# A change to a kernel

A Trainium2 kernel in raw Bass. Each change is traced through the code before it is run; then its result is given, and at the end why.

## The inputs

From the reference program:

~~~python
kernel_name = 'mk_dlrm_tower_d1_rec_r8_3c10ce'
~~~

The reference program's inputs, by name, type and shape:

~~~text
dense_ctx: float32 [2048, 16]
ids: int32 [2048, 39]
tbl_0: float32 [1000, 64]
tbl_1: float32 [12500, 64]
tbl_2: float32 [125000, 64]
tbl_3: float32 [12500, 64]
tbl_4: float32 [1000, 64]
tbl_5: float32 [1250, 64]
tbl_6: float32 [1250, 64]
tbl_7: float32 [125000, 64]
tbl_8: float32 [1250, 64]
tbl_9: float32 [12500, 64]
tbl_10: float32 [125000, 64]
tbl_11: float32 [1000, 64]
tbl_12: float32 [12500, 64]
tbl_13: float32 [12500, 64]
tbl_14: float32 [12500, 64]
tbl_15: float32 [1000, 64]
tbl_16: float32 [1250, 64]
tbl_17: float32 [1000, 64]
tbl_18: float32 [1000, 64]
tbl_19: float32 [12500, 64]
tbl_20: float32 [1000, 64]
tbl_21: float32 [1000, 64]
tbl_22: float32 [12500, 64]
tbl_23: float32 [1000, 64]
tbl_24: float32 [1000, 64]
tbl_25: float32 [1250, 64]
tbl_26: float32 [1000, 64]
tbl_27: float32 [1250, 64]
tbl_28: float32 [1000, 64]
tbl_29: float32 [1250, 64]
tbl_30: float32 [1000, 64]
tbl_31: float32 [1000, 64]
tbl_32: float32 [1000, 64]
tbl_33: float32 [1000, 64]
tbl_34: float32 [1250, 64]
tbl_35: float32 [1000, 64]
tbl_36: float32 [1000, 64]
tbl_37: float32 [1000, 64]
tbl_38: float32 [1000, 64]
W_top1: float32 [757, 512]
b_top1: float32 [512]
W_top2: float32 [512, 256]
b_top2: float32 [256]
W_top3: float32 [256, 1]
~~~

## The kernel

This version passes the check below. Lines that stand in the diff are not repeated here, as marked.

~~~python
import concourse.bass as bass
from concourse import mybir
from contextlib import ExitStack
VOCABS = [1000, 12500, 125000, 12500, 1000, 1250, 1250, 125000, 1250, 12500, 125000, 1000, 12500,
          12500, 12500, 1000, 1250, 1000, 1000, 12500, 1000, 1000, 12500, 1000, 1000, 1250, 1000,
          1250, 1000, 1250, 1000, 1000, 1000, 1000, 1250, 1000, 1000, 1000, 1000]
BATCH = 2048
DIM = 64
P = 128
NF = len(VOCABS)
NPAIR = NF * (NF - 1) // 2
NDENSE = 16
H1, H2 = 512, 256
R = 32
KINDS = [dict(vocab=1000, q=32, fpg=4), dict(vocab=1250, q=40, fpg=3)]
A_FIELDS = [f for f, v in enumerate(VOCABS) if v == 1000]
B_FIELDS = [f for f, v in enumerate(VOCABS) if v == 1250]
SMALL = A_FIELDS + B_FIELDS
NS = len(SMALL)
GROUPS = []
for fields, kind in ((A_FIELDS, KINDS[0]), (B_FIELDS, KINDS[1])):
    for first in range(0, len(fields), kind["fpg"]):
        n = min(kind["fpg"], len(fields) - first)
        GROUPS.append((kind["q"], n, len(fields) * 0 + first + (0 if kind is KINDS[0] else len(A_FIELDS)),
                       n * kind["q"]))
NG = len(GROUPS)
NGA = sum(g[0] == 32 for g in GROUPS)
MEDIUM = [f for f, v in enumerate(VOCABS) if v == 12500]
MR, MQ = 100, 125
DENSE_MEDIUM = MEDIUM[:1]
GATHERED = MEDIUM[1:] + [f for f, v in enumerate(VOCABS) if v == 125000]
NGAT = len(GATHERED)
ORDER = SMALL + DENSE_MEDIUM + GATHERED
NL = NS + 1
POS = {f: i for i, f in enumerate(ORDER)}
TILES = BATCH // P
# ... lines 37 to 48 stand in the diff
          c_field, c_part, c_pow2, c_onehot, c_select, c_ident, y_out):
    fp32, bf16, fp16, i32 = mybir.dt.float32, mybir.dt.bfloat16, mybir.dt.float16, mybir.dt.int32
    u32 = mybir.dt.uint32
    ALU = mybir.AluOpType
    ACT = mybir.ActivationFunctionType
    AX = mybir.AxisListType
    ctx = ExitStack()
    with ctx:
        def sb(name, shape, dt):
            return ctx.enter_context(nc.sbuf_tensor(name, shape, dt))
        def sem(name):
            return ctx.enter_context(nc.semaphore(name))
        ids_s = sb("ids_s", [P, TILES, NF], i32)
        ids_f = sb("ids_f", [NL, BATCH], i32)
# ... lines 63 to 69 stand in the diff
        mrows = sb("mrows", [MQ, MR * DIM], fp32)
        sums = sb("sums", [P, NG * R + MR], fp32)
# ... lines 72 to 87 stand in the diff
        s_parts = sb("s_parts", [SK, CHUNK], bf16)
        rowv = sb("rowv", [P, 2, CHUNK], fp32)
        z = sb("z", [P, KC - 1, CHUNK], fp32)
        zlast = sb("zlast", [LAST_K, BATCH], fp32)
        w1_s = sb("w1_s", [P, KC, H1], fp32)
        w2_s = sb("w2_s", [P, H1 // P, H2], fp32)
        w3_s = sb("w3_s", [P, H2 // P], fp32)
        b1_s = sb("b1_s", [P, H1 // P], fp32)
        b2_s = sb("b2_s", [P, H2 // P], fp32)
        h1_s = sb("h1_s", [P, H1 // P, CHUNK], fp32)
# ... lines 98 to 105 stand in the diff
        ld_part = sem("ld_part")
        ld_pow2 = sem("ld_pow2")
        ld_onehot = sem("ld_onehot")
        ld_select = sem("ld_select")
        ld_ident = sem("ld_ident")
        ld_rows = [sem(f"ld_rows{g}") for g in range(NG)]
        ld_mrows = [sem(f"ld_mrows{i}") for i in range(2)]
        ld_w = sem("ld_w")
        ld_dense = sem("ld_dense")
        quot_clear = sem("quot_clear")
        sums_clear = sem("sums_clear")
        prep = sem("prep")
        quot_ready = sem("quot_ready")
        bcast_ready = sem("bcast_ready")
        hot_ready = sem("hot_ready")
        mhot_ready = sem("mhot_ready")
        blocks_ready = sem("blocks_ready")
        looked_mm = sem("looked_mm")
# ... lines 124 to 135 stand in the diff
        cut_b_ready = sem("cut_b_ready")
        parts_ready = sem("parts_ready")
        select_ready = sem("select_ready")
        rowv_ready = sem("rowv_ready")
        z_ready = sem("z_ready")
        h1_ready = sem("h1_ready")
        h1_relu = sem("h1_relu")
        h2_ready = sem("h2_ready")
        h2_relu = sem("h2_relu")
        y_ready = sem("y_ready")
        y_copied = sem("y_copied")
# ... lines 147 to 153 stand in the diff
        def _(sp):
            nc.sync.sem_inc(y_stored, 16)
            sp.dma_start(ids_f[:, :], ids_field).then_inc(ld_ids, 16)
# ... lines 157 to 172 stand in the diff
        def _(pool):
            pool.wait_ge(ld_ids_s, 16)
            with nc.gpsimd.Fori(0, CHUNKS // SLOTS) as it:
                for s in range(SLOTS):
                    pool.wait_ge(grows_used[s], it + 1)
                    nc.gpsimd.tensor_copy(
                        index[:, s, :, :], ids_s[:, bass.ds(it * (SLOTS * TPC) + s * TPC, TPC), NL:NF]
                    ).then_inc(index_ready, 1)
                    pool.wait_ge(index_ready, s + 1)
                    for t in range(TPC):
                        for j in range(NGAT):
                            nc.gpsimd.indirect_dma_start(
                                out=grows[:, s, t, j, :], out_offset=None, in_=gathered[j],
                                in_offset=bass.IndirectOffsetOnAxis(ap=index[:, s, t, j:j + 1].bitcast(u32), axis=0),
                            ).then_inc(gathered_in[s], 16)
                nc.gpsimd.sem_clear(index_ready)
# ... lines 189 to 240 stand in the diff
            def link(ins):
                chain[0] += 1
                ins.then_inc(prep, 1)
                dve.wait_ge(prep, chain[0])
# ... lines 245 to 376 stand in the diff
                        pe.wait_ge(hot_ready, b * NG + 1)
                    elif g >= 7:
                        pe.wait_ge(hot_ready, b * NG + g - 5)
                    nc.tensor.matmul(ps[0:used, g % 7, :], onehot_w[:, g, 0:used], quot[:, bass.ds(b * 512, 512)],
                                     start=True, stop=True).then_inc(bcast_ready, 1)
                pe.wait_ge(mhot_ready, b + 1)
                nc.tensor.matmul(ps[0:MQ, 7, :], onehot_w[:, NG, 0:MQ], quot[:, bass.ds(b * 512, 512)],
                                 start=True, stop=True).then_inc(bcast_ready, 1)
# ... lines 385 to 457 stand in the diff
    import concourse.bacc as bacc
    from concourse.bass_utils import run_bass_kernel_spmd
    f32 = np.float32
    arrays = {}
    ids = np.ascontiguousarray(inputs["ids"])[:, ORDER]
    arrays["ids_sample"] = np.ascontiguousarray(ids.reshape(TILES, P, NF).transpose(1, 0, 2))
    arrays["ids_field"] = np.ascontiguousarray(ids[:, :NL].T)
    def filled(f, rows):
        table = np.asarray(inputs[f"tbl_{f}"])
        return np.concatenate([table, table[:rows - table.shape[0]]]).reshape(-1, R * DIM)
    arrays["rows_a"] = np.concatenate([filled(f, 32 * R) for f in A_FIELDS]).reshape(NGA, P, R * DIM)
    arrays["rows_b"] = np.concatenate([filled(f, 40 * R) for f in B_FIELDS])
    arrays["medium"] = np.asarray(inputs[f"tbl_{DENSE_MEDIUM[0]}"]).reshape(MQ, MR * DIM)
    for j, f in enumerate(GATHERED):
        arrays[f"gathered_{j}"] = np.asarray(inputs[f"tbl_{f}"])
    arrays["dense_t"] = np.ascontiguousarray(np.asarray(inputs["dense_ctx"]).T)
    arrays["w1"] = np.asarray(inputs["W_top1"])
    arrays["b1"] = np.ascontiguousarray(np.asarray(inputs["b_top1"]).reshape(H1 // P, P).T)
    arrays["w2"] = np.asarray(inputs["W_top2"])
    arrays["b2"] = np.ascontiguousarray(np.asarray(inputs["b_top2"]).reshape(H2 // P, P).T)
    arrays["w3"] = np.ascontiguousarray(np.asarray(inputs["W_top3"]).reshape(H2 // P, P).T)
    c_field = np.zeros((NL, 2), f32)
    c_field[:, 0], c_field[:, 1] = (R - 1) / 2, 1 / R
    c_field[NS:, 0], c_field[NS:, 1] = (MR - 1) / 2, 1 / MR
    part = np.arange(P)
    c_part = np.zeros((P, 12), f32)
    c_part[:, 0] = part
    for k in range(4):
        c_part[:, 1 + k] = part // 32 == k
    for k in range(3):
# ... lines 488 to 501 stand in the diff
    for n, (i, j) in enumerate(zip(rows, cols)):
        c_select[:, POS[i], 0, n] = 1
        c_select[:, POS[j], 1, n] = 1
    arrays["c_field"], arrays["c_part"], arrays["c_pow2"], arrays["c_onehot"] = c_field, c_part, c_pow2, c_onehot
    arrays["c_select"] = c_select.reshape(SK, 2, KC * P).astype(ml_dtypes.bfloat16)
    arrays["c_ident"] = np.eye(P, dtype=f32)
    nc = bacc.Bacc("TRN2", target_bir_lowering=False, num_devices=1)
    ap = {n: nc.dram_tensor(n, a.shape, mybir.dt.from_np(a.dtype), kind="ExternalInput").ap() for n, a in arrays.items()}
    y = nc.dram_tensor("y_out", (1, BATCH), mybir.dt.float32, kind="ExternalOutput").ap()
    tower(nc, ap["ids_sample"], ap["ids_field"], ap["rows_a"], ap["rows_b"], ap["medium"],
          [ap[f"gathered_{j}"] for j in range(NGAT)], ap["dense_t"], ap["w1"], ap["b1"], ap["w2"], ap["b2"],
          ap["w3"], ap["c_field"], ap["c_part"], ap["c_pow2"], ap["c_onehot"], ap["c_select"], ap["c_ident"], y)
    r = run_bass_kernel_spmd(nc, [arrays], core_ids=[0])
    return r.results[0]["y_out"].reshape(BATCH, 1)
~~~

## The check

Each version is built for the chip and then run in the instruction-level simulator with its race detector on. The run must end, and the outputs must be finite and agree with the reference within bounds. A version can fail by a data race, a semaphore race, a deadlock, NaN or inf, wrong values, a read of memory that it has not written, or a refusal by the build. The simulator fills memory that was never written with NaN and refuses most reads of bytes that still belong to an earlier tile.

## Change 1, to the kernel above

~~~diff
--- before.py
+++ after.py
@@ -37,12 +37,13 @@
 CHUNK = 256
 TPC = CHUNK // P
 CHUNKS = BATCH // CHUNK
-SLOTS = 4
+SLOTS = 2
 RING = 4
 KC = (NPAIR + NDENSE + P - 1) // P
 LAST_PAIRS = NPAIR - (KC - 1) * P
 LAST_K = LAST_PAIRS + NDENSE
 PARTS = 3
+QK = 64 + NS
 SK = PARTS * NF
 ROUND = 12582912.0
 def tower(nc, ids_sample, ids_field, rows_a, rows_b, medium, gathered, dense_t, w1, b1, w2, b2, w3,
@@ -63,7 +64,7 @@
         field_c = sb("field_c", [NL, 2], fp32)
         part_c = sb("part_c", [P, 12], fp32)
         pow2 = sb("pow2", [P, 7], i32)
-        onehot_w = sb("onehot_w", [65, NG + 1, P], fp16)
+        onehot_w = sb("onehot_w", [QK, NG + 1, P], fp16)
         select_w = sb("select_w", [SK, 2, KC * P], bf16)
         ident = sb("ident", [P, P], fp32)
         rows = sb("rows", [P, RING, R * DIM], fp32)
@@ -72,16 +73,16 @@
         rest = sb("rest", [P, NG * R + MR], fp32)
         sum_parts = sb("sum_parts", [P, PARTS, NG * R + MR], bf16)
         blocks = sb("blocks", [P, PARTS, NG, P], bf16)
-        quot = sb("quot", [65, BATCH], fp16)
+        quot = sb("quot", [QK, BATCH], fp16)
         hot = sb("hot", [P, NG + 1, BATCH], bf16)
         mquot = sb("mquot", [P, 2, TILES], fp32)
         mlow = sb("mlow", [P, TILES], i32)
-        bits = sb("bits", [P, 2, 2, NS, 5], i32)
-        mbits = sb("mbits", [P, 2, 2, 7], i32)
-        looked = sb("looked", [P, TILES, NL], fp32)
+        bits = sb("bits", [P, NS, 5], i32)
+        mbits = sb("mbits", [P, 7], i32)
         index = sb("index", [P, SLOTS, TPC, NGAT], i32)
         grows = sb("grows", [P, SLOTS, TPC, NGAT, DIM], fp32)
         s_all = sb("s_all", [P, TPC, PARTS, NF], fp32)
+        gsums = sb("gsums", [P, TPC, NGAT], fp32)
         cut_a = sb("cut_a", [SK, CHUNK], bf16)
         rest_a = sb("rest_a", [SK, CHUNK], fp32)
         cut_b = sb("cut_b", [SK, CHUNK], bf16)
@@ -98,8 +99,10 @@
         h2_s = sb("h2_s", [P, H2 // P, CHUNK], fp32)
         y_s = sb("y_s", [1, CHUNK], fp32)
         ps = ctx.enter_context(nc.psum_tensor("ps", [P, 8, 512], fp32))
-        X = [ps[:, 4 * s:4 * s + 4, :].rearrange("p (t b) n -> p t (b n)", t=2) for s in range(2)]
-        B_ROW, B_COL, B_SUM, B_H2 = 4, 5, 6, 7
+        X = ps[:, 0:2, :].rearrange("p b n -> p (b n)")
+        B_H1, B_ROW, B_COL, B_SUM, B_H2 = 2, 4, 5, 6, 7
+        def h1_ps(m):
+            return ps[:, B_H1 + m // 2, m % 2 * CHUNK:(m % 2 + 1) * CHUNK]
         ld_ids = sem("ld_ids")
         ld_ids_s = sem("ld_ids_s")
         ld_field = sem("ld_field")
@@ -124,12 +127,12 @@
         bits_ready = sem("bits_ready")
         small_step = sem("small_step")
         medium_step = sem("medium_step")
-        looked_ready = [sem(f"looked_ready{u}") for u in range(2)]
+        picked = sem("picked")
         index_ready = sem("index_ready")
         gathered_in = [sem(f"gathered_in{s}") for s in range(SLOTS)]
         grows_used = [sem(f"grows_used{s}") for s in range(SLOTS)]
         rows_used = sem("rows_used")
-        s_ready = sem("s_ready")
+        sums_in = sem("sums_in")
         st_ready = sem("st_ready")
         cut_a_ready = sem("cut_a_ready")
         rest_a_ready = sem("rest_a_ready")
@@ -147,7 +150,7 @@
         y_stored = sem("y_stored")
         NW = 7
         QB = BATCH // 512
-        PAIRS = TILES // 2
+        M1, M2 = H1 // P, H2 // P
         NZ = (KC + 1) // 2
         block = ctx.enter_context(nc.Block())
         @block.sync
@@ -157,16 +160,33 @@
             sp.dma_start(field_c[:, :], c_field).then_inc(ld_field, 16)
             sp.dma_start(onehot_w[:, :, :], c_onehot).then_inc(ld_onehot, 16)
             sp.dma_start(part_c[:, :], c_part).then_inc(ld_part, 16)
-            for g, (q, n, first, used) in enumerate(GROUPS):
-                src = rows_a[g, :, :] if q == 32 else rows_b[(first - len(A_FIELDS)) * q:(first - len(A_FIELDS) + n) * q, :]
+            def load_group(g):
+                q, n, first, used = GROUPS[g]
+                at = (first - len(A_FIELDS)) * q
+                src = rows_a[g, :, :] if g < NGA else rows_b[at:at + used, :]
                 if g >= RING:
                     sp.wait_ge(rows_used, g - RING + 1)
                 sp.dma_start(rows[0:used, g % RING, :], src).then_inc(ld_rows[g], 16)
+            for g in range(RING):
+                load_group(g)
             half = MR // 2 * DIM
             for i in range(2):
-                sp.dma_start(mrows[:, i * half:(i + 1) * half], medium[:, i * half:(i + 1) * half]).then_inc(ld_mrows[i], 16)
+                sp.dma_start(mrows[:, i * half:(i + 1) * half],
+                             medium[:, i * half:(i + 1) * half]).then_inc(ld_mrows[i], 16)
+            for g in range(RING, NG):
+                load_group(g)
+            sp.dma_start(ident[:, :], c_ident).then_inc(ld_ident, 16)
+            sp.dma_start(select_w[:, :, :], c_select).then_inc(ld_select, 16)
+            sp.dma_start(zlast[LAST_PAIRS:LAST_K, :], dense_t).then_inc(ld_w, 16)
+            sp.dma_start(b1_s[:, :], b1).then_inc(ld_w, 16)
+            sp.dma_start(b2_s[:, :], b2).then_inc(ld_w, 16)
+            sp.dma_start(w3_s[:, :], w3).then_inc(ld_w, 16)
+            sp.dma_start(w1_s[:, 0:KC - 1, :],
+                         w1[0:(KC - 1) * P, :].rearrange("(c p) n -> p c n", p=P)).then_inc(ld_w, 16)
+            sp.dma_start(w1_s[0:LAST_K, KC - 1, :], w1[(KC - 1) * P:NPAIR + NDENSE, :]).then_inc(ld_w, 16)
+            sp.dma_start(w2_s[:, :, :], w2.rearrange("(c p) n -> p c n", p=P)).then_inc(ld_w, 16)
             with nc.sync.Fori(0, CHUNKS) as c:
-                sp.wait_ge(y_copied, c + 2)
+                sp.wait_ge(y_copied, c + 1)
                 sp.dma_start(y_out[:, bass.ds(c * CHUNK, CHUNK)], y_s[:, :]).then_inc(y_stored, 16)
             sp.wait_ge(y_stored, 16 * CHUNKS + 16)
         @block.gpsimd
@@ -189,52 +209,53 @@
         @block.scalar
         def _(act):
             nc.scalar.sem_inc(hot_ready, 1)
-            nc.scalar.sem_inc(y_copied, 1)
             act.dma_start(ids_s[:, :, :], ids_sample).then_inc(ld_ids_s, 16)
             act.dma_start(pow2[:, :], c_pow2).then_inc(ld_pow2, 16)
-            act.dma_start(ident[:, :], c_ident).then_inc(ld_ident, 16)
-            act.dma_start(select_w[:, :, :], c_select).then_inc(ld_select, 16)
-            act.dma_start(w1_s[:, 0:KC - 1, :], w1[0:(KC - 1) * P, :].rearrange("(c p) n -> p c n", p=P)).then_inc(ld_w, 16)
-            act.dma_start(w1_s[0:LAST_K, KC - 1, :], w1[(KC - 1) * P:NPAIR + NDENSE, :]).then_inc(ld_w, 16)
-            act.dma_start(w2_s[:, :, :], w2.rearrange("(c p) n -> p c n", p=P)).then_inc(ld_w, 16)
-            act.dma_start(w3_s[:, :], w3).then_inc(ld_w, 16)
-            act.dma_start(b1_s[:, :], b1).then_inc(ld_w, 16)
-            act.dma_start(b2_s[:, :], b2).then_inc(ld_w, 16)
-            act.dma_start(zlast[LAST_PAIRS:LAST_K, :], dense_t).then_inc(ld_w, 16)
+            act.wait_ge(ld_part, 16)
             with nc.scalar.Fori(0, QB) as b:
                 for g, (q, n, first, used) in enumerate(GROUPS):
                     act.wait_ge(bcast_ready, b * (NG + 1) + g + 1)
-                    nc.scalar.activation(hot[0:used, g, bass.ds(b * 512, 512)], ps[0:used, g % 7, :],
-                                         ACT.Relu).then_inc(hot_ready, 1)
+                    nc.scalar.activation(hot[0:used, g, bass.ds(b * 512, 512)], ps[0:used, g % 7, :], ACT.Relu,
+                                         bias=part_c[0:used, 10:11] if g < NGA else part_c[0:used, 11:12]
+                                         ).then_inc(hot_ready, 1)
             act.wait_ge(ld_w, 16 * NW)
-            with nc.scalar.Fori(0, CHUNKS) as c:
-                act.wait_ge(st_ready, c + 2)
+            def cut(c):
+                act.wait_ge(st_ready, c + 1)
                 nc.scalar.activation(cut_a[:, :], ps[0:SK, B_SUM, 0:CHUNK], ACT.Copy).then_inc(cut_a_ready, 1)
                 act.wait_ge(rest_a_ready, c + 1)
                 nc.scalar.activation(cut_b[:, :], rest_a[:, :], ACT.Copy).then_inc(cut_b_ready, 1)
-                for k in range(NZ):
-                    act.wait_ge(select_ready, c * NZ + k + 1)
-                    if k > 0:
-                        act.wait_ge(z_ready, c * NZ + k)
-                    if k < NZ - 1:
-                        nc.scalar.activation(rowv[:, :, :], ps[:, B_ROW, :].rearrange("p (a n) -> p a n", a=2),
-                                             ACT.Copy).then_inc(rowv_ready, 2)
-                    else:
-                        nc.scalar.activation(rowv[:, 0, :], ps[:, B_ROW, 0:CHUNK], ACT.Copy).then_inc(rowv_ready, 1)
-                        nc.scalar.activation(rowv[0:LAST_PAIRS, 1, :], ps[0:LAST_PAIRS, B_ROW, CHUNK:],
-                                             ACT.Copy).then_inc(rowv_ready, 1)
-                for m in range(H1 // P):
-                    act.wait_ge(h1_ready, c * (H1 // P) + m + 1)
-                    nc.scalar.activation(h1_s[:, m, :], ps[:, m, 0:CHUNK], ACT.Relu,
-                                         bias=b1_s[:, m:m + 1]).then_inc(h1_relu, 1)
-                for m in range(H2 // P):
-                    act.wait_ge(h2_ready, c * (H2 // P) + m + 1)
-                    nc.scalar.activation(h2_s[:, m, :], ps[:, B_H2 if m == 0 else B_COL, 0:CHUNK], ACT.Relu,
+            def row_factor(c, k):
+                act.wait_ge(select_ready, c * NZ + k + 1)
+                if k < NZ - 1:
+                    nc.scalar.activation(rowv[:, :, :], ps[:, B_ROW, :].rearrange("p (a n) -> p a n", a=2),
+                                         ACT.Copy).then_inc(rowv_ready, 1)
+                else:
+                    nc.scalar.activation(rowv[:, 0, :], ps[:, B_ROW, 0:CHUNK], ACT.Copy)
+                    nc.scalar.activation(rowv[0:LAST_PAIRS, 1, :], ps[0:LAST_PAIRS, B_ROW, CHUNK:],
+                                         ACT.Copy).then_inc(rowv_ready, 1)
+            def layers(c, last):
+                row_factor(c, 1)
+                row_factor(c, 2)
+                for m in range(M1):
+                    if m % 2 == 0:
+                        act.wait_ge(h1_ready, c * (M1 // 2) + m // 2 + 1)
+                    nc.scalar.activation(h1_s[:, m, :], h1_ps(m), ACT.Relu, bias=b1_s[:, m:m + 1]).then_inc(h1_relu, 1)
+                if not last:
+                    cut(c + 1)
+                act.wait_ge(h2_ready, c + 1)
+                for m in range(M2):
+                    nc.scalar.activation(h2_s[:, m, :], ps[:, B_H2, m * CHUNK:(m + 1) * CHUNK], ACT.Relu,
                                          bias=b2_s[:, m:m + 1]).then_inc(h2_relu, 1)
+                if not last:
+                    row_factor(c + 1, 0)
                 act.wait_ge(y_ready, c + 1)
                 act.wait_ge(y_stored, (c + 1) * 16)
-                nc.scalar.activation(y_s[:, :], ps[0:1, B_ROW, 0:CHUNK],
-                                     ACT.Copy).then_inc(y_copied, 1)
+                nc.scalar.activation(y_s[:, :], ps[0:1, B_SUM, CHUNK:2 * CHUNK], ACT.Copy).then_inc(y_copied, 1)
+            cut(0)
+            row_factor(0, 0)
+            with nc.scalar.Fori(0, CHUNKS - 1) as c:
+                layers(c, False)
+            layers(CHUNKS - 1, True)
         @block.vector
         def _(dve):
             chain = [0]
@@ -245,132 +266,144 @@
             nc.vector.sem_inc(mhot_ready, 1)
             for s in range(SLOTS):
                 nc.vector.sem_inc(grows_used[s], 1)
-            for u in range(2):
-                nc.vector.sem_inc(looked_ready[u], 1)
             nc.vector.memset(quot[:, :].bitcast(fp32), 0.0).then_inc(quot_clear, 1)
             nc.vector.memset(sums[:, :], 0.0).then_inc(sums_clear, 1)
             dve.wait_ge(quot_clear, 1)
-            nc.vector.memset(quot[64:65, :], 1.0).then_inc(quot_ready, 1)
             dve.wait_ge(ld_ids, 16)
             dve.wait_ge(ld_field, 16)
             link(nc.vector.tensor_scalar(ids_f[:, :].bitcast(fp32), ids_f[:, :], field_c[:, 0:1], field_c[:, 1:2],
                                          ALU.subtract, ALU.mult))
             link(nc.vector.tensor_scalar(quot[0:NL, :], ids_f[:, :].bitcast(fp32), ROUND, ROUND, ALU.add, ALU.subtract))
-            nc.vector.tensor_tensor(quot[32:32 + NS, :], quot[0:NS, :], quot[0:NS, :], ALU.mult).then_inc(quot_ready, 1)
+            nc.vector.tensor_tensor(quot[64:QK, :], quot[0:NS, :], quot[0:NS, :], ALU.mult).then_inc(quot_ready, 1)
+            dve.wait_ge(ld_part, 16)
+            def one_hot_medium(b):
+                dve.wait_ge(bcast_ready, (b + 1) * (NG + 1))
+                nc.vector.tensor_scalar(hot[0:MQ, NG, b * 512:(b + 1) * 512], ps[0:MQ, 7, :], part_c[0:MQ, 0:1],
+                                        None, ALU.is_equal).then_inc(mhot_ready, 1)
+            def sum_group(g):
+                used = GROUPS[g][3]
+                dve.wait_ge(ld_rows[g], 16)
+                nc.vector.tensor_reduce(sums[0:used, g * R:(g + 1) * R],
+                                        rows[0:used, g % RING, :].rearrange("p (r d) -> p r d", d=DIM), AX.X,
+                                        ALU.add).then_inc(rows_used, 1)
+            dve.wait_ge(sums_clear, 1)
+            for g in range(RING):
+                sum_group(g)
+                if g:
+                    one_hot_medium(g - 1)
             dve.wait_ge(ld_ids_s, 16)
             mid = ids_s[:, :, NS]
             link(nc.vector.tensor_scalar(mquot[:, 0, :], mid, (MR - 1) / 2, 1.0 / MR, ALU.subtract, ALU.mult))
             link(nc.vector.tensor_scalar(mquot[:, 1, :], mquot[:, 0, :], ROUND, ROUND, ALU.add, ALU.subtract))
             link(nc.vector.scalar_tensor_tensor(out=mlow[:, :], in0=mquot[:, 1, :], scalar=-float(MR), in1=mid,
                                                 op0=ALU.mult, op1=ALU.add))
-            dve.wait_ge(ld_part, 16)
-            def one_hot_medium(b):
-                dve.wait_ge(bcast_ready, (b + 1) * (NG + 1))
-                nc.vector.tensor_scalar(hot[0:MQ, NG, b * 512:(b + 1) * 512], ps[0:MQ, 7, :], part_c[0:MQ, 0:1],
-                                        None, ALU.is_equal).then_inc(mhot_ready, 1)
-            dve.wait_ge(sums_clear, 1)
-            for g, (q, n, first, used) in enumerate(GROUPS):
-                dve.wait_ge(ld_rows[g], 16)
-                ins = nc.vector.tensor_reduce(sums[0:used, g * R:(g + 1) * R],
-                                              rows[0:used, g % RING, :].rearrange("p (r d) -> p r d", d=DIM), AX.X, ALU.add).then_inc(rows_used, 1)
-                if g % 2:
-                    one_hot_medium(g // 2)
             for i in range(2):
                 dve.wait_ge(ld_mrows[i], 16)
                 h = MR // 2
-                ins = nc.vector.tensor_reduce(
+                nc.vector.tensor_reduce(
                     sums[0:MQ, NG * R + i * h:NG * R + (i + 1) * h],
-                    mrows[:, i * h * DIM:(i + 1) * h * DIM].rearrange("p (r d) -> p r d", d=DIM), AX.X, ALU.add)
-            link(ins)
+                    mrows[:, i * h * DIM:(i + 1) * h * DIM].rearrange("p (r d) -> p r d", d=DIM), AX.X,
+                    ALU.add)
+            for g in range(RING, NG):
+                sum_group(g)
+                if g == RING:
+                    one_hot_medium(3)
+            dve.wait_ge(rows_used, NG)
             link(nc.vector.tensor_copy(sum_parts[:, 0, :], sums[:, :]))
             link(nc.vector.tensor_tensor(rest[:, :], sums[:, :], sum_parts[:, 0, :], ALU.subtract))
             link(nc.vector.tensor_copy(sum_parts[:, 1, :], rest[:, :]))
             link(nc.vector.tensor_tensor(sum_parts[:, 2, :], rest[:, :], sum_parts[:, 1, :], ALU.subtract))
             small = sum_parts[:, :, 0:NG * R].rearrange("p a (g r) -> p a g r", r=R)
             for f in range(4):
-                ins = nc.vector.tensor_scalar(blocks[:, :, 0:NGA, f * R:(f + 1) * R], small[:, :, 0:NGA, :],
-                                              part_c[:, 1 + f:2 + f], None, ALU.mult)
+                nc.vector.tensor_scalar(blocks[:, :, 0:NGA, f * R:(f + 1) * R], small[:, :, 0:NGA, :],
+                                        part_c[:, 1 + f:2 + f], None, ALU.mult)
             for f in range(3):
                 ins = nc.vector.tensor_scalar(blocks[:, :, NGA:NG, f * R:(f + 1) * R], small[:, :, NGA:NG, :],
                                               part_c[:, 5 + f:6 + f], None, ALU.mult)
             ins.then_inc(blocks_ready, 1)
             dve.wait_ge(ld_pow2, 16)
-            with nc.vector.Fori(0, PAIRS // 2) as i:
-                for u in range(2):
-                    nc.vector.tensor_tensor(
-                        bits[:, u, :, :, :],
-                        ids_s[:, bass.ds(i * 4 + 2 * u, 2), 0:NS].unsqueeze(3).broadcast_to([P, 2, NS, 5]),
-                        pow2[:, 0:5].unsqueeze(1).unsqueeze(1).broadcast_to([P, 2, NS, 5]),
-                        ALU.bitwise_and).then_inc(bits_ready, 1)
-                    dve.wait_ge(looked_mm, i * 2 + u + 1)
-                    nc.vector.tensor_tensor(
-                        mbits[:, u, :, :],
-                        mlow[:, bass.ds(i * 4 + 2 * u, 2)].unsqueeze(2).broadcast_to([P, 2, 7]),
-                        pow2[:, :].unsqueeze(1).broadcast_to([P, 2, 7]),
-                        ALU.bitwise_and).then_inc(bits_ready, 1)
-                    dve.wait_ge(bits_ready, 2 * u + 2)
-                    x = X[u][:, :, 0:NS * R].rearrange("p t (f r) -> p t f r", r=R)
-                    xm = X[u][:, :, NS * R:NS * R + MR]
-                    for step in range(7):
-                        k = 64 >> step
-                        n = min(k, MR - k)
+            x_small = X[:, 0:NS * R].rearrange("p (f r) -> p f r", r=R)
+            x_mid = X[:, NS * R:NS * R + MR]
+            def pick(c, t):
+                tile = c * TPC + t
+                nc.vector.tensor_tensor(
+                    bits[:, :, :], ids_s[:, bass.ds(tile, 1), 0:NS].rearrange("p t f -> p (t f)").unsqueeze(2).broadcast_to([P, NS, 5]),
+                    pow2[:, 0:5].unsqueeze(1).broadcast_to([P, NS, 5]), ALU.bitwise_and).then_inc(bits_ready, 1)
+                dve.wait_ge(looked_mm, tile + 1)
+                nc.vector.tensor_tensor(mbits[:, :], mlow[:, bass.ds(tile, 1)].broadcast_to([P, 7]), pow2[:, :],
+                                        ALU.bitwise_and).then_inc(bits_ready, 1)
+                dve.wait_ge(bits_ready, 2)
+                for step in range(7):
+                    k = 64 >> step
+                    n = min(k, MR - k)
+                    if step > 0:
+                        dve.wait_ge(medium_step, step)
+                    nc.vector.copy_predicated(x_mid[:, 0:n], mbits[:, 6 - step:7 - step].broadcast_to([P, n]),
+                                              x_mid[:, k:k + n]).then_inc(medium_step, 1)
+                    if step < 5:
+                        k = 16 >> step
                         if step > 0:
-                            dve.wait_ge(medium_step, u * 7 + step)
+                            dve.wait_ge(small_step, step)
                         nc.vector.copy_predicated(
-                            xm[:, :, 0:n], mbits[:, u, :, 6 - step:7 - step].broadcast_to([P, 2, n]),
-                            xm[:, :, k:k + n]).then_inc(medium_step, 1)
-                        if step < 5:
-                            k = 16 >> step
-                            if step > 0:
-                                dve.wait_ge(small_step, u * 5 + step)
-                            nc.vector.copy_predicated(
-                                x[:, :, :, 0:k], bits[:, u, :, :, 4 - step:5 - step].broadcast_to([P, 2, NS, k]),
-                                x[:, :, :, k:2 * k]).then_inc(small_step, 1)
-                    dve.wait_ge(small_step, u * 5 + 5)
-                    nc.vector.tensor_copy(looked[:, bass.ds(i * 4 + 2 * u, 2), 0:NS],
-                                          x[:, :, :, 0]).then_inc(looked_ready[u], 1)
-                    dve.wait_ge(medium_step, u * 7 + 7)
-                    nc.vector.tensor_copy(looked[:, bass.ds(i * 4 + 2 * u, 2), NS:NL],
-                                          xm[:, :, 0:1]).then_inc(looked_ready[u], 1)
+                            x_small[:, :, 0:k], bits[:, :, 4 - step:5 - step].broadcast_to([P, NS, k]),
+                            x_small[:, :, k:2 * k]).then_inc(small_step, 1)
+                dve.wait_ge(small_step, 5)
+                nc.vector.tensor_copy(s_all[:, t, :, 0:NS], x_small[:, :, 0].unsqueeze(1).broadcast_to([P, PARTS, NS]))
+                dve.wait_ge(medium_step, 7)
+                nc.vector.tensor_copy(s_all[:, t, :, NS:NL], x_mid[:, 0:1].unsqueeze(1).broadcast_to([P, PARTS, 1])).then_inc(picked, 1)
                 for step_sem in (bits_ready, small_step, medium_step):
                     nc.vector.sem_clear(step_sem)
-            for u in range(2):
-                dve.wait_ge(looked_ready[u], PAIRS + 1)
-            with nc.vector.Fori(0, CHUNKS // SLOTS) as it:
+            def sum_gathered(s, it):
+                dve.wait_ge(gathered_in[s], (it + 1) * (16 * TPC * NGAT))
+                nc.vector.tensor_reduce(gsums[:, :, :], grows[:, s, :, :, :], AX.X,
+                                        ALU.add).then_inc(grows_used[s], 1)
+                dve.wait_ge(grows_used[s], it + 2)
+                nc.vector.tensor_copy(s_all[:, :, :, NL:NF],
+                                      gsums[:, :, :].unsqueeze(2).broadcast_to([P, TPC, PARTS, NGAT])
+                                      ).then_inc(sums_in, 1)
+            def cut(c):
+                dve.wait_ge(cut_a_ready, c + 1)
+                nc.vector.scalar_tensor_tensor(out=rest_a[:, :], in0=cut_a[:, :], scalar=part_c[0:SK, 8:9],
+                                               in1=ps[0:SK, B_SUM, 0:CHUNK], op0=ALU.mult,
+                                               op1=ALU.add).then_inc(rest_a_ready, 1)
+                dve.wait_ge(cut_b_ready, c + 1)
+                nc.vector.scalar_tensor_tensor(out=s_parts[:, :], in0=cut_b[:, :], scalar=part_c[0:SK, 9:10],
+                                               in1=rest_a[:, :], op0=ALU.mult, op1=ALU.add).then_inc(parts_ready, 1)
+            def products(c, k):
+                dve.wait_ge(rowv_ready, c * NZ + k + 1)
+                if k < NZ - 1:
+                    nc.vector.tensor_tensor(z[:, 2 * k:2 * k + 2, :], rowv[:, :, :],
+                                            ps[:, B_COL, :].rearrange("p (a n) -> p a n", a=2),
+                                            ALU.mult).then_inc(z_ready, 1)
+                else:
+                    nc.vector.tensor_tensor(z[:, 2 * k, :], rowv[:, 0, :], ps[:, B_COL, 0:CHUNK], ALU.mult)
+                    nc.vector.tensor_tensor(zlast[0:LAST_PAIRS, bass.ds(c * CHUNK, CHUNK)], rowv[0:LAST_PAIRS, 1, :],
+                                            ps[0:LAST_PAIRS, B_COL, CHUNK:], ALU.mult).then_inc(z_ready, 1)
+            def step(c, s_next, it_next):
+                products(c, 1)
+                if s_next is not None:
+                    pick(c + 1, 0)
+                products(c, 2)
+                if s_next is not None:
+                    pick(c + 1, 1)
+                    sum_gathered(s_next, it_next)
+                    cut(c + 1)
+                    products(c + 1, 0)
+            pick(0, 0)
+            pick(0, 1)
+            sum_gathered(0, 0)
+            cut(0)
+            dve.wait_ge(ld_w, 16 * NW)
+            products(0, 0)
+            with nc.vector.Fori(0, CHUNKS // SLOTS - 1) as it:
                 for s in range(SLOTS):
-                    c = it * SLOTS + s
-                    dve.wait_ge(gathered_in[s], (it + 1) * (16 * TPC * NGAT))
-                    dve.wait_ge(st_ready, c + 1)
-                    nc.vector.tensor_reduce(s_all[:, :, 0, NL:NF], grows[:, s, :, :, :], AX.X, ALU.add).then_inc(grows_used[s], 1)
-                    ins = nc.vector.tensor_copy(s_all[:, :, 0, 0:NL], looked[:, bass.ds(it * (SLOTS * TPC) + s * TPC, TPC), :])
-                    ins.then_inc(s_ready, 1)
-                    dve.wait_ge(s_ready, c * 3 + 1)
-                    dve.wait_ge(grows_used[s], it + 2)
-                    for a in (1, 2):
-                        nc.vector.tensor_copy(s_all[:, :, a, :], s_all[:, :, 0, :]).then_inc(s_ready, 1)
-                    dve.wait_ge(cut_a_ready, c + 1)
-                    nc.vector.scalar_tensor_tensor(out=rest_a[:, :], in0=cut_a[:, :], scalar=part_c[0:SK, 8:9],
-                                                   in1=ps[0:SK, B_SUM, 0:CHUNK], op0=ALU.mult,
-                                                   op1=ALU.add).then_inc(rest_a_ready, 1)
-                    dve.wait_ge(cut_b_ready, c + 1)
-                    nc.vector.scalar_tensor_tensor(out=s_parts[:, :], in0=cut_b[:, :], scalar=part_c[0:SK, 9:10],
-                                                   in1=rest_a[:, :], op0=ALU.mult, op1=ALU.add).then_inc(parts_ready, 1)
-                    for k in range(NZ):
-                        dve.wait_ge(rowv_ready, (c * NZ + k + 1) * 2)
-                        if k < NZ - 1:
-                            nc.vector.tensor_tensor(z[:, 2 * k:2 * k + 2, :], rowv[:, :, :],
-                                                    ps[:, B_COL, :].rearrange("p (a n) -> p a n", a=2),
-                                                    ALU.mult).then_inc(z_ready, 1)
-                        else:
-                            nc.vector.tensor_tensor(z[:, 2 * k, :], rowv[:, 0, :], ps[:, B_COL, 0:CHUNK], ALU.mult)
-                            nc.vector.tensor_tensor(zlast[0:LAST_PAIRS, bass.ds(c * CHUNK, CHUNK)],
-                                                    rowv[0:LAST_PAIRS, 1, :], ps[0:LAST_PAIRS, B_COL, CHUNK:],
-                                                    ALU.mult).then_inc(z_ready, 1)
+                    step(it * SLOTS + s, (s + 1) % SLOTS, it + (s + 1) // SLOTS)
+            step(CHUNKS - 2, SLOTS - 1, CHUNKS // SLOTS - 1)
+            step(CHUNKS - 1, None, None)
         @block.tensor
         def _(pe):
-            nc.tensor.sem_inc(st_ready, 1)
             pe.wait_ge(ld_onehot, 16)
-            pe.wait_ge(quot_ready, 2)
+            pe.wait_ge(quot_ready, 1)
             with nc.tensor.Fori(0, QB) as b:
                 for g, (q, n, first, used) in enumerate(GROUPS):
                     if g == 0:
@@ -385,73 +418,93 @@
             pe.wait_ge(blocks_ready, 1)
             pe.wait_ge(hot_ready, QB * NG + 1)
             pe.wait_ge(mhot_ready, QB + 1)
-            with nc.tensor.Fori(0, PAIRS // 2) as i:
-                for u in range(2):
-                    pe.wait_ge(looked_ready[u], i * 2 + 1)
-                    for t in range(2):
-                        at = i * (4 * P) + (2 * u + t) * P
-                        for g, (q, n, first, used) in enumerate(GROUPS):
-                            for a in range(PARTS):
-                                nc.tensor.matmul(X[u][:, t, first * R:(first + n) * R],
-                                                 hot[0:used, g, bass.ds(at, P)], blocks[0:used, a, g, 0:n * R],
-                                                 start=a == 0, stop=a == PARTS - 1)
-                        for a in range(PARTS):
-                            ins = nc.tensor.matmul(X[u][:, t, NS * R:NS * R + MR], hot[0:MQ, NG, bass.ds(at, P)],
-                                                   sum_parts[0:MQ, a, NG * R:], start=a == 0, stop=a == PARTS - 1)
-                    ins.then_inc(looked_mm, 1)
-            for u in range(2):
-                pe.wait_ge(looked_ready[u], PAIRS + 1)
-            pe.wait_ge(ld_ident, 16)
-            pe.wait_ge(ld_select, 16)
-            pe.wait_ge(ld_w, 16 * NW)
-            with nc.tensor.Fori(0, CHUNKS) as c:
-                pe.wait_ge(s_ready, (c + 1) * 3)
+            def look_up(c, t):
+                tile = c * TPC + t
+                at = tile * P
+                for g, (q, n, first, used) in enumerate(GROUPS):
+                    for a in range(PARTS):
+                        nc.tensor.matmul(X[:, first * R:(first + n) * R], hot[0:used, g, bass.ds(at, P)],
+                                         blocks[0:used, a, g, 0:n * R], start=a == 0, stop=a == PARTS - 1)
+                for a in range(PARTS):
+                    ins = nc.tensor.matmul(X[:, NS * R:NS * R + MR], hot[0:MQ, NG, bass.ds(at, P)],
+                                           sum_parts[0:MQ, a, NG * R:], start=a == 0, stop=a == PARTS - 1)
+                ins.then_inc(looked_mm, 1)
+            def transpose_sums(c):
+                pe.wait_ge(picked, (c + 1) * TPC)
+                pe.wait_ge(sums_in, c + 1)
                 for t in range(TPC):
                     ins = nc.tensor.matmul(ps[0:SK, B_SUM, t * P:(t + 1) * P],
                                            s_all[:, t, :, :].rearrange("p a f -> p (a f)"), ident[:, :],
                                            start=True, stop=True)
                 ins.then_inc(st_ready, 1)
-                pe.wait_ge(parts_ready, c + 1)
-                def select(k):
-                    if k == 0:
-                        pe.wait_ge(y_copied, c + 1)
-                    else:
-                        pe.wait_ge(z_ready, c * NZ + k)
-                    for side, bank in ((0, B_ROW), (1, B_COL)):
-                        for a in range(2):
-                            kc = 2 * k + a
-                            m = P if kc < KC - 1 else LAST_PAIRS
-                            ins = nc.tensor.matmul(ps[0:m, bank, a * CHUNK:(a + 1) * CHUNK],
-                                                   select_w[:, side, kc * P:kc * P + m], s_parts[:, :],
-                                                   start=True, stop=True)
-                    ins.then_inc(select_ready, 1)
-                select(0)
-                for k in range(NZ):
-                    if k + 1 < NZ:
-                        select(k + 1)
-                    pe.wait_ge(z_ready, c * NZ + k + 1)
+            def select(c, k):
+                if k == 0:
+                    pe.wait_ge(parts_ready, c + 1)
+                else:
+                    pe.wait_ge(z_ready, c * NZ + k)
+                for side, bank in ((0, B_ROW), (1, B_COL)):
                     for a in range(2):
                         kc = 2 * k + a
-                        for m in range(H1 // P):
-                            if kc < KC - 1:
-                                ins = nc.tensor.matmul(ps[:, m, 0:CHUNK], w1_s[:, kc, m * P:(m + 1) * P], z[:, kc, :],
-                                                       start=kc == 0, stop=False)
-                            else:
-                                nc.tensor.matmul(ps[:, m, 0:CHUNK], w1_s[0:LAST_K, kc, m * P:(m + 1) * P],
-                                                 zlast[:, bass.ds(c * CHUNK, CHUNK)],
-                                                 start=False, stop=True).then_inc(h1_ready, 1)
-                for m in range(H2 // P):
-                    for k in range(H1 // P):
+                        m = P if kc < KC - 1 else LAST_PAIRS
+                        ins = nc.tensor.matmul(ps[0:m, bank, a * CHUNK:(a + 1) * CHUNK],
+                                               select_w[:, side, kc * P:kc * P + m], s_parts[:, :],
+                                               start=True, stop=True)
+                ins.then_inc(select_ready, 1)
+            def layer1(c, k):
+                pe.wait_ge(z_ready, c * NZ + k + 1)
+                for kc in (2 * k, 2 * k + 1):
+                    for m in range(M1):
+                        if kc < KC - 1:
+                            nc.tensor.matmul(h1_ps(m), w1_s[:, kc, m * P:(m + 1) * P], z[:, kc, :],
+                                             start=kc == 0 and m % 2 == 0, stop=False, skip_group_check=True)
+                        else:
+                            ins = nc.tensor.matmul(h1_ps(m), w1_s[0:LAST_K, kc, m * P:(m + 1) * P],
+                                                   zlast[:, bass.ds(c * CHUNK, CHUNK)], start=False, stop=True,
+                                                   skip_group_check=True)
+                            if m % 2:
+                                ins.then_inc(h1_ready, 1)
+            def layer2(c):
+                for m in range(M2):
+                    for k in range(M1):
                         if m == 0:
-                            pe.wait_ge(h1_relu, c * (H1 // P) + k + 1)
-                        ins = nc.tensor.matmul(ps[:, B_H2 if m == 0 else B_COL, 0:CHUNK], w2_s[:, k, m * P:(m + 1) * P],
-                                               h1_s[:, k, :], start=k == 0, stop=k == H1 // P - 1)
-                    ins.then_inc(h2_ready, 1)
-                for k in range(H2 // P):
-                    pe.wait_ge(h2_relu, c * (H2 // P) + k + 1)
-                    ins = nc.tensor.matmul(ps[0:1, B_ROW, 0:CHUNK], w3_s[:, k:k + 1], h2_s[:, k, :],
-                                           start=k == 0, stop=k == H2 // P - 1)
+                            pe.wait_ge(h1_relu, c * M1 + k + 1)
+                        ins = nc.tensor.matmul(ps[:, B_H2, m * CHUNK:(m + 1) * CHUNK], w2_s[:, k, m * P:(m + 1) * P],
+                                               h1_s[:, k, :], start=k == 0, stop=k == M1 - 1)
+                ins.then_inc(h2_ready, 1)
+            def layer3(c):
+                for k in range(M2):
+                    pe.wait_ge(h2_relu, c * M2 + k + 1)
+                    ins = nc.tensor.matmul(ps[0:1, B_SUM, CHUNK:2 * CHUNK], w3_s[:, k:k + 1], h2_s[:, k, :],
+                                           start=k == 0, stop=k == M2 - 1)
                 ins.then_inc(y_ready, 1)
+            def step(c, last):
+                select(c, 1)
+                layer1(c, 0)
+                if not last:
+                    look_up(c + 1, 0)
+                select(c, 2)
+                layer1(c, 1)
+                if not last:
+                    pe.wait_ge(picked, (c + 1) * TPC + 1)
+                    look_up(c + 1, 1)
+                layer1(c, 2)
+                if not last:
+                    transpose_sums(c + 1)
+                layer2(c)
+                if not last:
+                    select(c + 1, 0)
+                layer3(c)
+            look_up(0, 0)
+            pe.wait_ge(picked, 1)
+            look_up(0, 1)
+            pe.wait_ge(ld_ident, 16)
+            transpose_sums(0)
+            pe.wait_ge(ld_select, 16)
+            select(0, 0)
+            pe.wait_ge(ld_w, 16 * NW)
+            with nc.tensor.Fori(0, CHUNKS - 1) as c:
+                step(c, False)
+            step(CHUNKS - 1, True)
 def kernel(**inputs):
     import numpy as np
     import ml_dtypes
@@ -488,14 +541,15 @@
         c_part[:, 5 + k] = part // 40 == k
     c_part[:, 8] = -1.0 * (part >= NF)
     c_part[:, 9] = -1.0 * (part >= 2 * NF)
+    c_part[:, 10] = 1 - (part % 32) ** 2
+    c_part[:, 11] = 1 - (part % 40) ** 2
     c_pow2 = np.tile(2 ** np.arange(7, dtype=np.int32), (P, 1)).astype(np.int32)
-    c_onehot = np.zeros((65, NG + 1, P), np.float16)
+    c_onehot = np.zeros((QK, NG + 1, P), np.float16)
     for g, (q, n, first, used) in enumerate(GROUPS):
         for p in range(used):
             h = p % q
             c_onehot[first + p // q, g, p] = 2 * h
-            c_onehot[32 + first + p // q, g, p] = -1
-            c_onehot[64, g, p] = 1 - h * h
+            c_onehot[64 + first + p // q, g, p] = -1
     c_onehot[NS, NG, :] = 1
     c_select = np.zeros((PARTS, NF, 2, KC * P), f32)
     rows, cols = np.triu_indices(NF, k=1)
~~~

### Trace

1. The hunks, in order.
- Constants: SLOTS 4→2; QK = 64+NS.
- Buffers: `onehot_w` and `quot` grow to QK partitions; `bits` and `mbits` lose their slots; `looked` goes; `gsums` is new.
- PSUM: X becomes banks 0-1, h1 two halves each in banks 2-3, ROW 4, COL 5, SUM 6, H2 7.
- Semaphores: `picked` and `sums_in` replace `looked_ready` and `s_ready`.
- SP: reordered loads, seven `ld_w` loads, y wait c+1.
- ACT: Relu bias from `part_c`, pipelined `layers`.
- DVE: square to `quot[64:QK]`, reordered sums, `pick`, `sum_gathered`, `cut`, `products`.
- PE: `look_up`, `transpose_sums`, `select`, layers.
- Host: `c_part` columns 10 and 11, `c_onehot`.

2. Sizes. There are 20 A fields and 8 B fields, so NS=28, NG=8, NGA=5, NL=29, NGAT=10. KC=6, LAST_PAIRS=101, LAST_K=117, SK=117, NZ=3, QK=92. SBUF shrinks: `grows` goes from 20480 to 10240 bytes, and `looked` leaves.

3. One-hot. Does the matmul over 92 rows read unwritten rows? `memset(quot...)` covers all 92 and is waited for by `quot_clear`. Rows 0-28 are quotients and rows 64-91 squares, at most 39²=1521, exact in fp16. The sum 2hq−q² plus bias 1−h² gives 1−(h−q)², whose Relu is the one-hot. Column 10 uses p%32 and column 11 p%40, matching `g < NGA`. The square follows a `link`, both its inputs start at partition 0, and its output starts at 64. `quot_ready` has one increment and PE waits 1. ACT waits `ld_part`. Row 28 serves the medium group. Closed.

4. Loads. `ld_w` gets zlast, b1, b2, w3, w1, w1 tail and w2: 7 = NW. Groups 4..7 wait `rows_used` 1..4, which DVE gives in its first four `sum_group` calls. Can those calls stall? `one_hot_medium(0..2)` needs `bcast_ready` 9, 18, 27. PE reaches them on `hot_ready` from ACT and on `mhot_ready` b+1, which the priming `sem_inc` supplies for b=0 and the preceding medium call after that. `one_hot_medium(3)` follows group 4. Totals: `mhot_ready` 5, `hot_ready` 33, as PE waits. `rows_used` 8 is the completion of the last reduction. The medium reductions lie earlier on DVE, whose queue the Trainium skill's PSUM page calls strict FIFO, with a pipeline flush per op. The wait supplies the same-engine read-after-write guard.

5. X layout. Groups occupy columns 0-640 by 128, then 640, 736, 832-896, and the medium one 896-996. The boundary 512 falls between groups 3 and 4, so no matmul crosses a bank. Each group finishes three parts before the next `start`. B groups use at most 96 block columns, all written.

6. X reuse. `look_up(c+1, 0)` follows `transpose_sums(c)`, which waited `picked` 2c+2. `look_up(c+1, 1)` waits 2c+3, the end of `pick(c+1, 0)`. For c=0: 2 and 3. For the last prefetch, c=6: 14 and 15. `picked` is on the last copy of `pick`, after the copy that reads x_small. No PE write meets a DVE access in banks 0-1.

7. `pick` semaphores. `bits_ready` reaches 2, `small_step` 5 and `medium_step` 7, each waited to its full count before `sem_clear`. Only DVE increments and waits on them. Each predicated copy waits for the one before. The first medium step has n=36, reading 64..99, within X. The operand `ids_s[:, bass.ds(tile, 1), 0:NS].rearrange("p t f -> p (t f)")` merges a size-1 dim with step 39 and a 28-element run. The address pattern is well defined since t has one value; whether the builder merges it is not printed.

8. `s_all` reuse. `pick(c+1, 0)` comes after `products(c, 1)`, which needs `row_factor(c, 1)`, thus `select(c, 1)`, issued on PE after `transpose_sums(c)`. MATMULs complete in program order by the Trainium skill's TensorE page, so the transposes have read `s_all`. `sums_in` c+1 and `picked` 2c+2 cover all 39 columns of all three parts.

9. Gathers. DVE runs slots c%2: the loop it=0..2 covers c=0..5, then `step(6, 1, 3)` takes slot 1 at (3+1)·320=1280, matching four Pool trips of 20 DMAs. Pool waits `grows_used[s]` it+1, primed by 1, so trip 1 needs the slot's first reduction. DVE waits it+2 before reading `gsums`. Closed.

10. h1 accumulation. Two column halves share a bank; does the second lose its sum? At kc=0, m=0 has `start` and clears bank 2's bits; m=1 without `start` overwrites where bits are clear, then accumulates. The m=2/m=3 pair does likewise in bank 3. No later `start` touches either bank in that chunk. This is the skill's idiom of `first_mm` only on the first matmul, with disjoint columns. `h1_ready` gives two per chunk; ACT waits 2c+1 and 2c+2, and each bank is complete when read. The next chunk's writes follow the `h1_relu` waits of `layer2`.

11. Bank 6 holds transposed sums and y. Can `layer3(c)` collide with the cut? `select(c+1, 0)` precedes it and waits `parts_ready` c+2, after both engines' reads. Can `transpose_sums(c+2)` overwrite or collide with the y copy, now that PE never waits on `y_copied`? Before it, `select(c+1, 2)` waits z_ready 3(c+1)+2, thus `products(c+1, 1)`, thus `rowv_ready` from `row_factor(c+1, 1)`. That activation is behind the y copy on the strict FIFO ACT queue. The order holds, for example c=0 before `transpose_sums(2)`.

12. Banks 4, 5, `rowv` and `z`. `select(c, k)` waits for products k−1, which implies the row factor was read. `select(c+1, 0)` follows `layer1(c, 2)`, which waited 3c+3. `rowv` is rewritten only after `select_ready`, which is after the product that read it. The tail pair of ACT copies has one increment on the second; ACT's FIFO covers the first. `z` is rewritten after `select(c+1, ...)`, later on PE than the layer1 reads.

13. Cut buffers. `s_parts(c+1)` needs `st_ready` c+2, after `select(c, 2)` on PE. `rest_a` is read by DVE only after ACT's `cut_b_ready`, a valid guard. Bank 7 is rewritten only after `layer3` has waited both `h2_relu`; `h2_s` is rewritten after the next `h2_ready`.

14. Cyclic waits for step c: select 1 → row factor 1 → product 1 → select 2 → row factor 2 → product 2. PE needs `picked` only after select 2 is issued, while DVE's `pick(c+1, 0)` has its look-up already. Then layer1 2 → ACT relus → cut, while DVE is at `cut(c+1)`. After that come select(c+1, 0), h2 relus, row factor 0, layer3 and the y copy. No cycle. `y_stored` (c+1)·16 equals the primed 16 plus c stores; SP waits `y_copied` c+1, unprimed now. The last step drops all prefetch on each engine alike.

15. Weighing. No race, stall or unwritten read was found. The riskiest new access is `transpose_sums` over bank 6 beside the y copy, closed by `pe.wait_ge(z_ready, c * NZ + k)` through ACT order. The half-bank h1 sums close on `start=kc == 0 and m % 2 == 0`. What remains is the builder's view of the size-1 merge. The forecast is a pass.

Verdict before the run: it passes the check (chance of passing: 87 in 100).

### Result

The version passed the check.

## Why change 1 passed

A near version failed with a data race:

~~~text
PsumBankConflict: PSUM bank conflict (core 0): Activation READ(ps) and the earlier PE WRITE(ps) both use PSUM bank 2, partitions 0-31, and nothing orders them: the earlier instruction is PE instruction #180 and engine Activation is only synchronized with PE instructions through #179.
Prior Instruction I-1272 :  PE Matmult out=[dt.float32@ps_set+1280:[[4096, 128], [1, 256]]] in=[dt.float32@zlast_set:R[PE_tmp_1269][[2048, 117], [1, 256]], dt.float32@w1_s_set+2688:[[3072, 117], [1, 128]]] start_tensor_calc=False stop_tensor_calc=True tile_size=(128, 128) tile_position=(0, 0)  update:S[h1_ready]++1
[cut]
~~~

From that version to this one (the hunks that bear on the fault; 3 others are left out):

~~~diff
--- before.py
+++ after.py
@@ -238,10 +238,11 @@
                 row_factor(c, 2)
                 for m in range(M1):
-                    act.wait_ge(h1_ready, c * M1 + m + 1)
+                    if m % 2 == 0:
+                        act.wait_ge(h1_ready, c * (M1 // 2) + m // 2 + 1)
                     nc.scalar.activation(h1_s[:, m, :], h1_ps(m), ACT.Relu, bias=b1_s[:, m:m + 1]).then_inc(h1_relu, 1)
                 if not last:
                     cut(c + 1)
+                act.wait_ge(h2_ready, c + 1)
                 for m in range(M2):
-                    act.wait_ge(h2_ready, c * M2 + m + 1)
                     nc.scalar.activation(h2_s[:, m, :], ps[:, B_H2, m * CHUNK:(m + 1) * CHUNK], ACT.Relu,
                                          bias=b2_s[:, m:m + 1]).then_inc(h2_relu, 1)
@@ -458,7 +459,9 @@
                                              start=kc == 0 and m % 2 == 0, stop=False, skip_group_check=True)
                         else:
-                            nc.tensor.matmul(h1_ps(m), w1_s[0:LAST_K, kc, m * P:(m + 1) * P],
-                                             zlast[:, bass.ds(c * CHUNK, CHUNK)], start=False, stop=True,
-                                             skip_group_check=True).then_inc(h1_ready, 1)
+                            ins = nc.tensor.matmul(h1_ps(m), w1_s[0:LAST_K, kc, m * P:(m + 1) * P],
+                                                   zlast[:, bass.ds(c * CHUNK, CHUNK)], start=False, stop=True,
+                                                   skip_group_check=True)
+                            if m % 2:
+                                ins.then_inc(h1_ready, 1)
             def layer2(c):
                 for m in range(M2):
@@ -468,5 +471,5 @@
                         ins = nc.tensor.matmul(ps[:, B_H2, m * CHUNK:(m + 1) * CHUNK], w2_s[:, k, m * P:(m + 1) * P],
                                                h1_s[:, k, :], start=k == 0, stop=k == M1 - 1)
-                    ins.then_inc(h2_ready, 1)
+                ins.then_inc(h2_ready, 1)
             def layer3(c):
                 for k in range(M2):
~~~

Both h1 halves of a pair share one PSUM bank. `h1_ps(0)` and `h1_ps(1)` are columns 0-255 and 256-511 of bank 2, and m=2 and m=3 share bank 3. The easiest break is ACT reading one half while PE still writes the other.

The near version did that. Each last-kc matmul incremented `h1_ready`, and ACT waited `c * M1 + m + 1`. The m=0 increment therefore released the read while the m=1 matmul was still open. The message's PE write goes to `ps_set+1280`, which is 2·512+256, and its weights come from `w1_s_set+2688`, which is 5·512+128. Both give m=1. ACT was synchronized only through #179, and the conflicting write is #180.

Here `if m % 2: ins.then_inc(h1_ready, 1)` counts once per bank, after the second half. ACT waits `c * (M1 // 2) + m // 2 + 1`. PE matmuls complete in program order, so both halves are done.

Bank 7 has the same shape. The increment now follows both m passes, and ACT waits `h2_ready` c+1 before either read. The near version's per-half h2 wait would have the same hazard (not run).

The deciding rule, that two engines may not touch one bank × quadrant at once even at disjoint columns, comes from the message and from the Trainium skill's PSUM page.

On a chip. No chip run of this version is shown, and a pass in the simulator leaves that open.

The trace in hindsight. The forecast was right. Step 10 decided it: "`h1_ready` gives two per chunk; ACT waits 2c+1 and 2c+2, and each bank is complete when read". That recounts correctly as c·2+0+1 and c·2+1+1. 

One gap remains. Step 13 covers the rewrite of bank 7 but never asks whether ACT reads its first half while PE writes the second. The single `ins.then_inc(h2_ready, 1)` after the m loop closes that. Step 15 ranked the bank 6 reuse as riskiest, while the near run failed in bank 2. The result settles the doubt of step 7 about the builder accepting the size-1 merge `"p t f -> p (t f)"`.

To carry over. When outputs that had their own PSUM banks are packed two to a bank on the same partitions, check that the reader's semaphore counts the last write into the whole bank, not only the write of the half it reads, or that the write of the other half waits until the read is done.
